# Hand-over of the two PSUM banks between the source-table and destination-table passes of a GNN layer with residual layer norm, general edge path selected

A Trainium2 kernel in raw Bass, reviewed for correctness before it was run.

## The reference

~~~python
import numpy as np
import jax
import jax.numpy as jnp
def _softmax(x, axis=-1):
    return jax.nn.softmax(x, axis=axis)
def _gelu(x):
    return jax.nn.gelu(x, approximate=True)
def _silu(x):
    return jax.nn.silu(x)
def _sigmoid(x):
    return jax.nn.sigmoid(x)
def _layernorm(x, axis=-1, eps=1e-05):
    m = jnp.mean(x, axis=axis, keepdims=True)
    v = jnp.var(x, axis=axis, keepdims=True)
    return (x - m) / jnp.sqrt(v + eps)
def _scatter_add(tgt, idx, src, axis=0):
    return tgt.at[idx].add(src)
def _segment_sum(src, seg, n):
    return jax.ops.segment_sum(src, seg, n)
kernel_name = 'mk_gnn_resnorm_d1_gnn_r8_6c7342'
def setup_inputs(seed: int=0):
    np.random.seed(seed)
    _w = jnp.asarray
    def _rec_inputs():
        import jax
        import jax.numpy as jnp
        _gk = jax.random.key(seed)
        x = -0.0005121 + 1.001 * jax.random.normal(jax.random.fold_in(_gk, 1), (12500, 64), jnp.float32)
        _s = jax.random.randint(jax.random.fold_in(_gk, 2), (100000,), 0, 12500, jnp.int32)
        _d = jax.random.randint(jax.random.fold_in(_gk, 3), (100000,), 0, 12500, jnp.int32)
        _loop = jnp.arange(12500, dtype=jnp.int32)
        src = jnp.concatenate([_s, _d, _loop])
        dst = jnp.concatenate([_d, _s, _loop])
        _o = jnp.argsort(dst, stable=True)
        src = src[_o]
        dst = dst[_o]
        edge_attr_32 = 0.000216709 + 1.00012 * jax.random.normal(jax.random.fold_in(_gk, 12), (212500, 32), jnp.float32)
        return (x, src, dst, edge_attr_32)
    x, src, dst, edge_attr_32 = _rec_inputs()
    def _L0_gnn_setup():
        import jax, jax.numpy as jnp
        import numpy as np
        N_NODES = 6250
        N_EDGES = 100000
        D_NODE = 64
        D_EDGE = 32
        D_HID = 128
        def _mlp(x, W1, b1, W2, b2):
            return jax.nn.relu(x @ W1 + b1) @ W2 + b2
        key = jax.random.key(seed)
        ks = jax.random.split(key, 12)
        inp = {'nodes': jax.random.normal(ks[0], (N_NODES, D_NODE), dtype=jnp.float32), 'row': jax.random.randint(ks[1], (N_EDGES,), 0, N_NODES, dtype=jnp.int32), 'col': jax.random.randint(ks[2], (N_EDGES,), 0, N_NODES, dtype=jnp.int32), 'edge_features': jax.random.normal(ks[3], (N_EDGES, D_EDGE), dtype=jnp.float32)}
        d_in_msg = 2 * D_NODE + D_EDGE
        inp['mW1'] = jax.random.normal(ks[4], (d_in_msg, D_HID), dtype=jnp.float32) / np.sqrt(d_in_msg)
        inp['mb1'] = jnp.zeros((D_HID,), dtype=jnp.float32)
        inp['mW2'] = jax.random.normal(ks[5], (D_HID, D_NODE), dtype=jnp.float32) / np.sqrt(D_HID)
        inp['mb2'] = jnp.zeros((D_NODE,), dtype=jnp.float32)
        d_in_upd = 2 * D_NODE
        inp['uW1'] = jax.random.normal(ks[6], (d_in_upd, D_HID), dtype=jnp.float32) / np.sqrt(d_in_upd)
        inp['ub1'] = jnp.zeros((D_HID,), dtype=jnp.float32)
        inp['uW2'] = jax.random.normal(ks[7], (D_HID, D_NODE), dtype=jnp.float32) / np.sqrt(D_HID)
        inp['ub2'] = jnp.zeros((D_NODE,), dtype=jnp.float32)
        return inp
    _L0_gnn_all = _L0_gnn_setup()
    _L0_gnn_in = {k: v for k, v in _L0_gnn_all.items() if k in ('mW1', 'mb1', 'mW2', 'mb2', 'uW1', 'ub1', 'uW2', 'ub2')}
    del _L0_gnn_all
    return {'x': x, 'src': src, 'dst': dst, 'edge_attr_32': edge_attr_32, 'L0_gnn_mW1': _L0_gnn_in['mW1'], 'L0_gnn_mb1': _L0_gnn_in['mb1'], 'L0_gnn_mW2': _L0_gnn_in['mW2'], 'L0_gnn_mb2': _L0_gnn_in['mb2'], 'L0_gnn_uW1': _L0_gnn_in['uW1'], 'L0_gnn_ub1': _L0_gnn_in['ub1'], 'L0_gnn_uW2': _L0_gnn_in['uW2'], 'L0_gnn_ub2': _L0_gnn_in['ub2']}
def reference(x, src, dst, edge_attr_32, L0_gnn_mW1, L0_gnn_mb1, L0_gnn_mW2, L0_gnn_mb2, L0_gnn_uW1, L0_gnn_ub1, L0_gnn_uW2, L0_gnn_ub2):
    import jax
    import jax.numpy as jnp
    def _L0_gnn_ref(nodes, row, col, edge_features, mW1, mb1, mW2, mb2, uW1, ub1, uW2, ub2):
        import jax, jax.numpy as jnp
        import numpy as np
        N_NODES = 6250
        N_EDGES = 100000
        D_NODE = 64
        D_EDGE = 32
        D_HID = 128
        def _mlp(x, W1, b1, W2, b2):
            return jax.nn.relu(x @ W1 + b1) @ W2 + b2
        msg_in = jnp.concatenate([nodes[row], nodes[col], edge_features], axis=-1)
        messages = _mlp(msg_in, mW1, mb1, mW2, mb2)
        aggregated = jax.ops.segment_sum(messages, col, num_segments=nodes.shape[0])
        upd_in = jnp.concatenate([nodes, aggregated], axis=-1)
        return _mlp(upd_in, uW1, ub1, uW2, ub2)
    x = _layernorm(x + _L0_gnn_ref(x, src, dst, edge_attr_32, L0_gnn_mW1, L0_gnn_mb1, L0_gnn_mW2, L0_gnn_mb2, L0_gnn_uW1, L0_gnn_ub1, L0_gnn_uW2, L0_gnn_ub2), axis=-1)
    return x
_drawn_inputs = setup_inputs
def setup_inputs(seed=0):
    import zlib
    import numpy as np
    out = dict(_drawn_inputs(seed))
    spreads = {'L0_gnn_mb1': (0.0, 0.1),
     'L0_gnn_mb2': (0.0, 0.1),
     'L0_gnn_ub1': (0.0, 0.437),
     'L0_gnn_ub2': (0.0, 0.358)}
    factors = {}
    for name, (base, spread) in spreads.items():
        noise = np.random.default_rng([zlib.crc32(name.encode()), seed]).standard_normal(out[name].shape)
        drawn = base * np.exp(spread * noise) if base else spread * noise
        out[name] = jnp.asarray(drawn.astype(out[name].dtype))
    for name, factor in factors.items():
        out[name] = (out[name] * factor).astype(out[name].dtype)
    return out
~~~

## The kernel before

This version failed with a data race:

~~~text
PsumBankConflict: PSUM bank conflict (core 0): Activation READ(ps_pre0) and the earlier PE WRITE(ps_pre0) both use PSUM bank 2, partitions 0-31, and nothing orders them: the earlier instruction is PE instruction #106 and engine Activation is only synchronized with PE instructions through #100. Two engines may not access one 2048-byte PSUM bank within the same 32-partition quadrant at the same time, reads included and whether or not their bytes overlap (here partitions 0-127 on PE and 0-52 on Activation): the bank is one single-ported RAM per partition and the hardware does not arbitrate. On trn2 the NEFF runs to completion and NRT reports TRAINIUM_NC_ERROR_TYPE_PSUM_COLLISION (NRT_EXEC_COMPLETED_WITH_ERR, code 1004), a colliding read can return corrupted data and a colliding Activation or DVE write is mostly dropped; measured for every pairing of a PE write, an Activation read or write and a DVE read or write in one block, clean across quadrants and across banks. Order the two with a semaphore wait, or put them on different banks. (neuron-cc's scheduler fences such pairs, in a pass concourse does not run; Tile serializes the accesses to each PSUM bank.)
Prior Instruction I-1433 :  PE Matmult out=[dt.float32@ps_pre0_set+384:[[512, 128], [1, 128]]] in=[dt.float32@w_dst_set:[[128, 64], [1, 128]], dt.float32@xdeg_set+3:[[12500, 64], [4, 128]]] start_tensor_calc=True stop_tensor_calc=True tile_size=(64, 128) tile_position=(0, 0)  update:S[rows_made]++1
[cut]
~~~

~~~python
from contextlib import ExitStack
import concourse.bass as bass
from concourse import mybir
F32 = mybir.dt.float32
I32 = mybir.dt.int32
ALU = mybir.AluOpType
ACT = mybir.ActivationFunctionType
AX_X = mybir.AxisListType.X
P = 128
N, E = 12500, 212500
D, DE, H = 64, 32, 128
EPS = 1e-5
TILES = 4
GE = TILES * P
NG = -(-E // GE)
TAIL = E - (NG - 1) * GE
RING = 6
ITERS = NG // RING
REST = NG - ITERS * RING
RE = E - ITERS * RING * GE
ET = -(-E // P)
WIN = P - DE
WMAX = N - WIN
NC = 192
NP = NC // 2
CHUNKS = N // NC
LAST = (N - CHUNKS * NC) // 2
LAG = 7
XC = 4 * P
XN = N // XC
XLAST = (N - XN * XC) // 4
XL = 4
TABLE = [(q, P if q < XN else XLAST) for q in range(XN + 1)]
GR = H + 1
SUM_ROWS = -(-(N + P) // P) * P
assert REST == 2 and TAIL < P and RING % 2 == 0 and 0 < LAST <= NP
assert N == 2 * (CHUNKS * NP + LAST) and N == 4 * (XN * P + XLAST) and CHUNKS > ITERS - LAG
def gnn_kernel(nc, x, xT, srcT, dst, dstT, edgeT, mW1, mb1, mW2T, mb2, uW1, ub1, uW2, ub2, out):
    table_src = nc.dram_tensor("table_src", (N, H), F32, kind="Internal").ap()
    table_dst = nc.dram_tensor("table_dst", (N, H), F32, kind="Internal").ap()
    starts_d = nc.dram_tensor("starts_d", (NG, 1), F32, kind="Internal").ap()
    sums_d = nc.dram_tensor("sums_d", (SUM_ROWS, GR), F32, kind="Internal").ap()
    with ExitStack() as ctx:
        def sb(name, shape, dt=F32):
            return ctx.enter_context(nc.sbuf_tensor(name, shape, dt))
        def pb(name, shape):
            return ctx.enter_context(nc.psum_tensor(name, shape, F32))
        def sem(name):
            return ctx.enter_context(nc.semaphore(name))
        agg = sb("agg", [P, N])
        xdeg = sb("xdeg", [P, N])
        dst_i = sb("dst_i", [P, NG * TILES], I32)
        dst_rel = sb("dst_rel", [P, NG * TILES])
        start_b = sb("start_b", [P, NG])
        start_i = sb("start_i", [1, NG], I32)
        idx = sb("idx", [P, RING, TILES], I32)
        gath = sb("gath", [P, RING, GE])
        onehot = sb("onehot", [P, RING, TILES * WIN])
        lhs = sb("lhs", [P, RING, GE])
        rhs = sb("rhs", [P, RING, H])
        hid = sb("hid", [P, RING, GE])
        deg = sb("deg", [P, RING])
        ident = sb("ident", [P, P])
        iota = sb("iota", [P, WIN])
        ones = sb("ones", [P, P])
        w_src = sb("w_src", [D, H])
        w_dst = sb("w_dst", [D, H])
        mb1b = sb("mb1b", [P, 4, H])
        mw2t = sb("mw2t", [D, H])
        mb2c = sb("mb2c", [D, D + 1])
        uw1b = sb("uw1b", [D, H])
        w_agg = sb("w_agg", [H, H])
        w_x = sb("w_x", [D + 1, H])
        ub1c = sb("ub1c", [H, 1])
        uw2 = sb("uw2", [H, D])
        ub2b = sb("ub2b", [P, 2, D])
        eps = sb("eps", [P, 1])
        upd = sb("upd", [H, NC])
        xrow = sb("xrow", [NP, 2, D])
        y = sb("y", [NP, 2, D])
        yc = sb("yc", [NP, 2, D])
        sq = sb("sq", [NP, 2, D])
        yout = sb("yout", [NP, 2, D])
        stat = sb("stat", [NP, 4, 2])
        low = sb("low", [ITERS, RING])
        high = sb("high", [ITERS, RING])
        late = sb("late", [ITERS, RING])
        bad = sb("bad", [ITERS, 1])
        bound = sb("bound", [ITERS, 1])
        dst_x = sb("dst_x", [1, RE], I32)
        low_x = sb("low_x", [1, REST])
        high_x = sb("high_x", [1, REST])
        late_x = sb("late_x", [1, REST])
        bad_x = sb("bad_x", [1, 1])
        fits = sb("fits", [1, 1], I32)
        dst_s = lhs[0:ITERS, :, :].bitcast(I32)
        rows = (gath, hid)
        g_e = lhs[WIN:P, 0, 0:P]
        g_w = rhs[WIN:P, 0, :]
        g_src = gath[:, 0, 0:H]
        g_dst = gath[:, 1, 0:H]
        g_old = gath[:, 2, 0:GR]
        g_new = gath[:, 3, 0:GR]
        g_h = hid[:, 0, 0:GR]
        g_same = lhs[:, 1, 0:P]
        g_less = lhs[:, 2, 0:P]
        g_tmp = lhs[:, 3, 0:P]
        g_col_b = lhs[:, 4, 0:P]
        g_spare, g_dcol, g_again, g_to = (deg[:, i:i + 1] for i in range(4))
        g_isrc = idx[:, 0, 0:1]
        g_idst = idx[:, 1, 0:1]
        g_iout = idx[:, 2, 0:1]
        ps_turn = [pb(f"ps_turn{i}", [P, GE]) for i in range(2)]
        ps_pre = [pb(f"ps_pre{i}", [P, GE]) for i in range(2)]
        ps_sum = [pb(f"ps_sum{i}", [P, GE]) for i in range(2)]
        ps_node = pb("ps_node", [P, GE])
        ps_iota = pb("ps_iota", [P, GE])
        weights_in = sem("weights_in")
        mb1_in = sem("mb1_in")
        node_w_in = sem("node_w_in")
        edge_w_in = sem("edge_w_in")
        dst_in = sem("dst_in")
        stats_in = sem("stats_in")
        x_in = [sem(f"x_in{i}") for i in range(-(-(XN + 1) // XL))]
        memsets = sem("memsets")
        consts = sem("consts")
        chain = sem("chain")
        rows_made = sem("rows_made")
        rows_out = [sem(f"rows_out{i}") for i in range(2)]
        rows_stored = [sem(f"rows_stored{i}") for i in range(RING)]
        node_w = sem("node_w")
        node_w_out = sem("node_w_out")
        starts_made = sem("starts_made")
        starts_stored = sem("starts_stored")
        starts_in = sem("starts_in")
        bad_made = sem("bad_made")
        bad_summed = sem("bad_summed")
        starts_ready = sem("starts_ready")
        fits_ready = sem("fits_ready")
        iota_up = sem("iota_up")
        cleared = sem("cleared")
        idx_in = [sem(f"idx_in{i}") for i in range(RING)]
        edge_in = [sem(f"edge_in{i}") for i in range(RING)]
        win_in = [sem(f"win_in{i}") for i in range(RING)]
        gathered = [sem(f"gathered{i}") for i in range(RING)]
        onehot_made = sem("onehot_made")
        turned = sem("turned")
        lhs_made = sem("lhs_made")
        pre_made = sem("pre_made")
        hsum_made = sem("hsum_made")
        hid_made = sem("hid_made")
        summed = sem("summed")
        added = sem("added")
        xrow_in = sem("xrow_in")
        upd_pre = sem("upd_pre")
        upd_made = sem("upd_made")
        y_pre = sem("y_pre")
        y_made = sem("y_made")
        var_made = sem("var_made")
        dev_made = sem("dev_made")
        yout_made = sem("yout_made")
        out_stored = sem("out_stored")
        y_step = sem("y_step")
        inv_made = sem("inv_made")
        passed = sem("passed")
        g_consts = sem("g_consts")
        g_step = sem("g_step")
        g_in = sem("g_in")
        g_zero = sem("g_zero")
        g_cleared = sem("g_cleared")
        g_got = sem("g_got")
        g_col = sem("g_col")
        g_mm = sem("g_mm")
        g_ready = sem("g_ready")
        g_comb = sem("g_comb")
        g_done = sem("g_done")
        g_put = sem("g_put")
        g_back = sem("g_back")
        g_turn = sem("g_turn")
        g_copied = sem("g_copied")
        block = ctx.enter_context(nc.Block())
        def after(eng, s, value):
            if not isinstance(value, int) or value > 0:
                eng.wait_ge(s, value)
        def shape(group):
            return (1, TAIL) if isinstance(group, int) and group == NG else (TILES, P)
        def after(eng, s, value):
            if not isinstance(value, int) or value > 0:
                eng.wait_ge(s, value)
        def let(eng):
            eng.sem_inc(passed, 1)
        def cols(start, count):
            return slice(start, start + count) if isinstance(start, int) else bass.ds(start, count)
        def group(it, k, back=0):
            it, k = it + (k - back) // RING, (k - back) % RING
            s = it * RING + k
            return None if isinstance(s, int) and not 0 <= s < NG else (s, it, k)
        def shape(s):
            return (1, TAIL) if isinstance(s, int) and s == NG - 1 else (TILES, P)
        def groups(eng, step, node):
            for k in range(RING):
                step(0, k)
            with eng.Fori(1, LAG) as it:
                for k in range(RING):
                    step(it, k)
            with eng.Fori(LAG, ITERS) as it:
                for k in range(RING):
                    step(it, k)
                    node(it - LAG, k, NP)
            for k in range(REST + 3):
                step(ITERS, k)
            for c in range(ITERS - LAG, CHUNKS + 1):
                for k in range(RING):
                    node(c, k, NP if c < CHUNKS else LAST)
        def all_nodes(eng, node):
            for k in range(RING):
                node(0, k, NP)
            with eng.Fori(1, CHUNKS) as c:
                for k in range(RING):
                    node(c, k, NP)
            for k in range(RING):
                node(CHUNKS, k, LAST)
        def tiles(eng, tile):
            tile(0, P)
            with eng.Fori(1, ET - 1) as t:
                tile(t, P)
            tile(ET - 1, E - (ET - 1) * P)
        def blocks(eng, part):
            part(0, P)
            with eng.Fori(1, N // P) as b:
                part(b, P)
            part(N // P, N % P)
        def stored(eng, phase, k):
            eng.wait_ge(rows_stored[k], 16 * sum(q % RING == k for p in range(phase + 1) for q, _ in TABLE))
        @block.sync
        def _(sp):
            sp.dma_start(w_src[:, :], mW1[0:D, :]).then_inc(weights_in, 16)
            sp.dma_start(w_dst[0:D, :], mW1[D:2 * D, :]).then_inc(weights_in, 16)
            for i in range(len(x_in)):
                at = slice(i * XL * XC, min((i + 1) * XL * XC, N))
                sp.dma_start(xdeg[0:D, at], xT[:, at]).then_inc(x_in[i], 16)
                if i == 0:
                    whole = ITERS // 16 * 16
                    by_iter = dst[0:ITERS * RING * GE].rearrange("(p r n) -> p r n", p=ITERS, r=RING)
                    sp.dma_start(dst_s[0:whole, :, :], by_iter[0:whole, :, :]).then_inc(stats_in, 16)
                    sp.dma_start(dst_s[whole:ITERS, :, :], by_iter[whole:ITERS, :, :]).then_inc(stats_in, 16)
                    sp.dma_start(dst_x[:, :], dst[E - RE:E].rearrange("(a n) -> a n", a=1)).then_inc(stats_in, 16)
            sp.dma_start(dst_i[:, :], dstT).then_inc(dst_in, 16)
            for j in range(4):
                sp.dma_start(mb1b[:, j, :], mb1.broadcast_to([P, H])).then_inc(mb1_in, 16)
            for phase, table in enumerate((table_src, table_dst)):
                for q, m in TABLE:
                    sp.wait_ge(rows_out[phase], q + 1)
                    to = table[q * XC:q * XC + 4 * m, :]
                    sp.dma_start(to.rearrange("(p j) h -> p (j h)", j=4), rows[phase][0:m, q % RING, :]).then_inc(rows_stored[q % RING], 16)
                if phase == 0:
                    for k in range(RING):
                        sp.dma_start(rhs[WIN:P, k, :], mW1[2 * D:, :]).then_inc(edge_w_in, 16)
                    sp.dma_start(mw2t[:, :], mW2T).then_inc(node_w_in, 16)
                    sp.dma_start(mb2c[:, D:D + 1], mb2).then_inc(node_w_in, 16)
                    sp.dma_start(uw1b[:, :], uW1[D:, :]).then_inc(node_w_in, 16)
                    sp.dma_start(w_x[0:D, :], uW1[0:D, :]).then_inc(node_w_in, 16)
                    sp.dma_start(ub1c[:, :], ub1).then_inc(node_w_in, 16)
                    sp.dma_start(uw2[:, :], uW2).then_inc(node_w_in, 16)
                    for j in range(2):
                        sp.dma_start(ub2b[:, j, :], ub2.broadcast_to([P, D])).then_inc(node_w_in, 16)
            sp.wait_ge(starts_ready, 1)
            sp.wait_ge(fits_ready, 1)
            fit = sp.value_load(fits[0:1, 0:1], min_val=0, max_val=1)
            for k in range(RING):
                stored(sp, 1, k)
            def step(it, k):
                if not group(it, k):
                    return
                s, _, _ = group(it, k)
                t, m = shape(s)
                after(sp, gathered[k], it * (16 * TILES))
                sp.dma_start(idx[:, k, :], srcT[:, cols(s * TILES, TILES)]).then_inc(idx_in[k], 16)
                after(sp, pre_made, s - RING + 1)
                sp.dma_start(lhs[WIN:P, k, 0:t * m], edgeT[:, cols(s * GE, t * m)]).then_inc(edge_in[k], 16)
                start = sp.value_load(start_i[0:1, cols(s, 1)], min_val=0, max_val=WMAX)
                sp.dma_start(rhs[0:WIN, k, :], table_dst[bass.ds(start, WIN), :]).then_inc(win_in[k], 16)
            def node(c, k, m):
                at = cols(c * NC, 2 * m)
                if k == 5:
                    after(sp, y_made, c)
                    sp.dma_start(xrow[0:m, :, :], x[at, :].rearrange("(p j) f -> p j f", j=2)).then_inc(xrow_in, 16)
            with sp.If(fit == 2):
                groups(sp, step, node)
            with sp.Else():
                sp.wait_ge(g_zero, 1)
                sp.dma_start(sums_d.rearrange("(r p) g -> p r g", p=P),
                             g_new.rearrange("p (a g) -> p a g", a=1).broadcast_to([P, SUM_ROWS // P, GR])).then_inc(g_cleared, 16)
                def load(t, m):
                    after(sp, g_put, t * 16)
                    let(sp)
                    sp.dma_start(g_isrc[0:m, :], srcT[0:m, cols(t, 1)], allow_slow_non_contiguous=True).then_inc(g_in, 16)
                    sp.dma_start(g_idst[0:m, :], dstT[0:m, cols(t, 1)], allow_slow_non_contiguous=True).then_inc(g_in, 16)
                    sp.dma_start(g_e[:, 0:m], edgeT[:, cols(t * P, m)]).then_inc(g_in, 16)
                tiles(sp, load)
                sp.wait_ge(g_put, 16 * ET)
                def back(b, m):
                    after(sp, g_turn, b)
                    sp.dma_start(g_old[0:m, :], sums_d[cols(b * P, m), :]).then_inc(g_back, 16)
                blocks(sp, back)
                all_nodes(sp, node)
            sp.wait_ge(out_stored, 16 * (CHUNKS + 1))
        @block.gpsimd
        def _(pool):
            def then(n, ins):
                ins.then_inc(consts, 1)
                pool.wait_ge(consts, n)
            then(1, nc.gpsimd.memset(ones[:, :], 1.0))
            then(2, nc.gpsimd.memset(ident[:, :], 1.0))
            then(3, nc.gpsimd.affine_select(out=ident[:, :], in_=ident[:, :], compare_op=ALU.is_equal, fill=0.0, base=0,
                                            pattern=[[-1, P]], channel_multiplier=1))
            then(4, nc.gpsimd.iota(iota[:, :], [[1, WIN]], base=0, channel_multiplier=0,
                                   allow_small_or_imprecise_dtypes=True))
            then(5, nc.gpsimd.iota(bound[:, :], [[0, 1]], base=NC * (2 - LAG), channel_multiplier=NC,
                                   allow_small_or_imprecise_dtypes=True))
            then(6, nc.gpsimd.memset(mb2c[:, 0:D], 0.0))
            then(7, nc.gpsimd.memset(eps[:, :], EPS))
            nc.gpsimd.memset(agg[:, :], 0.0).then_inc(cleared, 1)
            pool.wait_ge(cleared, 1)
            nc.gpsimd.memset(xdeg[D:D + 1, :], 0.0).then_inc(cleared, 1)
            pool.wait_ge(cleared, 2)
            pool.wait_ge(starts_made, 2)
            loop = ITERS * RING
            pool.dma_start(starts_d[0:loop, :].rearrange("(p n) a -> p (n a)", p=ITERS), low[:, :]).then_inc(starts_stored, 16)
            pool.dma_start(starts_d[loop:NG, :].rearrange("n a -> a n"), low_x[:, :]).then_inc(starts_stored, 16)
            pool.wait_ge(starts_stored, 32)
            pool.dma_start(start_b[:, :], starts_d.rearrange("n a -> a n").broadcast_to([P, NG])).then_inc(starts_in, 16)
            pool.wait_ge(fits_ready, 1)
            fit = pool.value_load(fits[0:1, 0:1], min_val=0, max_val=1)
            for k in range(RING):
                stored(pool, 0, k)
            def step(it, k):
                if not group(it, k):
                    return
                s, _, _ = group(it, k)
                t, m = shape(s)
                pool.wait_ge(idx_in[k], it * 16 + 16)
                after(pool, hsum_made, s - RING + 1)
                let(pool)
                for j in range(t):
                    pool.indirect_dma_start(gath[0:m, k, j * H:(j + 1) * H], None, table_src,
                                            bass.IndirectOffsetOnAxis(ap=idx[0:m, k, j:j + 1], axis=0)).then_inc(gathered[k], 16)
            with pool.If(fit == 2):
                groups(pool, step, lambda c, k, m: None)
            with pool.Else():
                for k in range(RING):
                    stored(pool, 1, k)
                nc.gpsimd.memset(g_less, 1.0).then_inc(memsets, 1)
                pool.wait_ge(memsets, 1)
                nc.gpsimd.affine_select(out=g_less, in_=g_less, compare_op=ALU.is_gt, fill=0.0, base=0,
                                        pattern=[[-1, P]], channel_multiplier=1).then_inc(g_consts, 1)
                nc.gpsimd.iota(g_spare, [[0, 1]], base=N, channel_multiplier=1,
                               allow_small_or_imprecise_dtypes=True).then_inc(g_consts, 1)
                pool.wait_ge(g_cleared, 16)
                def tile(t, m):
                    pool.wait_ge(g_in, t * 48 + 48)
                    after(pool, g_put, t * 16)
                    let(pool)
                    for got, table, ix in ((g_src, table_src, g_isrc), (g_dst, table_dst, g_idst), (g_old, sums_d, g_idst)):
                        pool.indirect_dma_start(got[0:m, :], None, table,
                                                bass.IndirectOffsetOnAxis(ap=ix[0:m, :], axis=0)).then_inc(g_got, 16)
                    pool.wait_ge(g_done, t + 1)
                    let(pool)
                    pool.indirect_dma_start(sums_d, bass.IndirectOffsetOnAxis(ap=g_iout[0:m, :], axis=0),
                                            g_new[0:m, :], None).then_inc(g_put, 16)
                tiles(pool, tile)
        @block.tensor
        def _(pe):
            pe.wait_ge(weights_in, 32)
            def make_rows(phase):
                for q, m in TABLE:
                    pe.wait_ge(x_in[q // XL], 16)
                    if phase and q < 2:
                        pe.wait_ge(rows_out[0], len(TABLE) - 1 + q)
                    else:
                        after(pe, rows_out[phase], q - 1)
                    for j in range(4):
                        mm = nc.tensor.matmul(ps_pre[q % 2][0:m, j * H:(j + 1) * H], xdeg[0:D, q * XC + j:q * XC + 4 * m:4],
                                              (w_src, w_dst)[phase][:, :], start=True, stop=True)
                    mm.then_inc(rows_made, 1)
            make_rows(0)
            pe.wait_ge(bad_made, 2)
            pe.wait_ge(consts, 7)
            nc.tensor.matmul(ps_turn[0][0:1, 0:1], bad[:, :], ones[0:ITERS, 0:1], start=True, stop=False)
            nc.tensor.matmul(ps_turn[0][0:1, 0:1], bad_x[:, :], ones[0:1, 0:1], start=False, stop=True).then_inc(bad_summed, 1)
            make_rows(1)
            pe.wait_ge(node_w_in, 16 * 8)
            nc.tensor.matmul(ps_node[:, 0:H], mw2t[:, :], uw1b[:, :], start=True, stop=True)
            nc.tensor.matmul(ps_node[0:D + 1, H:2 * H], mb2c[:, :], uw1b[:, :], start=True, stop=True).then_inc(node_w, 1)
            pe.wait_ge(fits_ready, 1)
            pe.wait_ge(rows_out[1], len(TABLE))
            pe.wait_ge(edge_w_in, 16 * RING)
            fit = pe.value_load(fits[0:1, 0:1], min_val=0, max_val=1)
            def turn(s, it, k):
                t, m = shape(s)
                pe.wait_ge(onehot_made, s + 1)
                after(pe, lhs_made, s - 1)
                for j in range(t):
                    mm = nc.tensor.transpose(ps_turn[k % 2][0:WIN, j * P:j * P + m],
                                             onehot[0:m, k, j * WIN:(j + 1) * WIN], ident[0:m, 0:m])
                mm.then_inc(turned, 1)
            def pre(s, it, k):
                t, m = shape(s)
                pe.wait_ge(lhs_made, s + 1)
                pe.wait_ge(edge_in[k], it * 16 + 16)
                pe.wait_ge(win_in[k], it * 16 + 16)
                after(pe, hsum_made, s - 1)
                for j in range(t):
                    mm = nc.tensor.matmul(ps_pre[k % 2][0:m, j * H:(j + 1) * H], lhs[:, k, j * P:j * P + m], rhs[:, k, :],
                                          start=True, stop=True)
                mm.then_inc(pre_made, 1)
            def summing(s, it, k):
                t, m = shape(s)
                pe.wait_ge(hid_made, s + 1)
                after(pe, added, 2 * (s - 1))
                for j in range(t):
                    nc.tensor.matmul(ps_sum[k % 2][:, 0:WIN], hid[0:m, k, j * H:(j + 1) * H],
                                     onehot[0:m, k, j * WIN:(j + 1) * WIN], start=(j == 0), stop=(j == t - 1))
                nc.tensor.matmul(ps_sum[k % 2][:, P:P + WIN], deg[0:WIN, k:k + 1].broadcast_to([WIN, P]), ident[0:WIN, 0:WIN],
                                 start=True, stop=True).then_inc(summed, 1)
            def step(it, k):
                for back, stage in ((0, turn), (1, pre), (2, summing)):
                    if group(it, k, back):
                        stage(*group(it, k, back))
            def node(c, k, m, general=False):
                if k == 0:
                    if general:
                        pe.wait_ge(g_copied, 2 * (N // P + 1))
                        after(pe, y_made, c)
                    else:
                        last = c * RING + (LAG - 1) * RING
                        pe.wait_ge(added, 2 * NG if isinstance(c, int) else 2 * last)
                        after(pe, y_made, c)
                    if isinstance(c, int) or not general:
                        pe.wait_ge(node_w_out, 2)
                    at = cols(c * NC, 2 * m)
                    nc.tensor.matmul(ps_node[:, 0:2 * m], w_agg[:, :], agg[:, at], start=True, stop=False)
                    nc.tensor.matmul(ps_node[:, 0:2 * m], w_x[:, :], xdeg[0:D + 1, at], start=False, stop=True).then_inc(upd_pre, 1)
                if k == 1:
                    pe.wait_ge(upd_made, c + 1)
                    for j in range(2):
                        mm = nc.tensor.matmul(ps_node[0:m, 2 * P + j * D:2 * P + (j + 1) * D], upd[:, j:2 * m:2], uw2[:, :],
                                              start=True, stop=True)
                    mm.then_inc(y_pre, 1)
            with pe.If(fit == 2):
                groups(pe, step, node)
            with pe.Else():
                def tile(t, m):
                    pe.wait_ge(g_in, t * 48 + 48)
                    pe.wait_ge(g_col, t + 1)
                    nc.tensor.matmul(ps_pre[0][0:m, 0:H], g_e[:, 0:m], g_w, start=True, stop=True)
                    nc.tensor.transpose(ps_turn[0][0:m, 0:m], g_col_b[0:m, 0:m], ident[0:m, 0:m]).then_inc(g_mm, 1)
                    pe.wait_ge(g_ready, t + 1)
                    nc.tensor.matmul(ps_sum[0][0:m, 0:GR], g_same[0:m, 0:m], g_h[0:m, :], start=True, stop=True).then_inc(g_comb, 1)
                tiles(pe, tile)
                def part(b, m):
                    pe.wait_ge(g_back, b * 16 + 16)
                    after(pe, g_copied, 2 * b)
                    nc.tensor.transpose(ps_turn[0][:, 0:m], g_old[0:m, 0:H], ident[0:m, 0:m])
                    nc.tensor.transpose(ps_turn[1][0:D + 1, 0:m], g_old[0:m, GR - D - 1:GR], ident[0:m, 0:m]).then_inc(g_turn, 1)
                blocks(pe, part)
                all_nodes(pe, lambda c, k, m: node(c, k, m, True))
        @block.scalar
        def _(act):
            for q, m in TABLE:
                act.wait_ge(rows_made, q + 1)
                after(act, rows_stored[q % RING], q // RING * 16)
                nc.scalar.copy(rows[0][0:m, q % RING, :], ps_pre[q % 2][0:m, :]).then_inc(rows_out[0], 1)
            act.wait_ge(node_w, 1)
            nc.scalar.copy(w_agg[:, :], ps_node[:, 0:H]).then_inc(node_w_out, 1)
            nc.scalar.copy(w_x[D:D + 1, :], ps_node[D:D + 1, H:2 * H]).then_inc(node_w_out, 1)
            act.wait_ge(fits_ready, 1)
            fit = act.value_load(fits[0:1, 0:1], min_val=0, max_val=1)
            def copy_turned(s, it, k):
                t, m = shape(s)
                act.wait_ge(turned, s + 1)
                after(act, summed, s - RING + 1)
                nc.scalar.activation(lhs[0:WIN, k, 0:t * m], ps_turn[k % 2][0:WIN, 0:t * m], ACT.Copy,
                                     accum_out=deg[0:WIN, k:k + 1]).then_inc(lhs_made, 1)
            def relu(s, it, k):
                t, m = shape(s)
                act.wait_ge(hsum_made, s + 1)
                h = hid[0:m, k, 0:t * H]
                nc.scalar.activation(h, h, ACT.Relu).then_inc(hid_made, 1)
            def step(it, k):
                for back, stage in ((0, copy_turned), (1, relu)):
                    if group(it, k, back):
                        stage(*group(it, k, back))
            def node(c, k, m):
                if k == 0:
                    act.wait_ge(upd_pre, c + 1)
                    after(act, y_pre, c)
                    nc.scalar.activation(upd[:, 0:2 * m], ps_node[:, 0:2 * m], ACT.Relu, bias=ub1c[:, 0:1]).then_inc(upd_made, 1)
                if k == 3:
                    act.wait_ge(var_made, c + 1)
                    nc.scalar.activation(stat[0:m, 3, :], stat[0:m, 2, :], ACT.Sqrt, bias=eps[0:m, 0:1], scale=1.0 / D).then_inc(dev_made, 1)
                if k == 5:
                    act.wait_ge(yout_made, c + 1)
                    act.dma_start(out[cols(c * NC, 2 * m), :].rearrange("(p j) f -> p j f", j=2),
                                  yout[0:m, :, :]).then_inc(out_stored, 16)
            with act.If(fit == 2):
                groups(act, step, node)
            with act.Else():
                def part(b, m):
                    act.wait_ge(g_turn, b + 1)
                    at = cols(b * P, m)
                    nc.scalar.copy(agg[:, at], ps_turn[0][:, 0:m]).then_inc(g_copied, 1)
                    nc.scalar.copy(xdeg[D:D + 1, at], ps_turn[1][D:D + 1, 0:m]).then_inc(g_copied, 1)
                act.wait_ge(cleared, 2)
                blocks(act, part)
                all_nodes(act, node)
        @block.vector
        def _(dve):
            steps = [0]
            def link(ins):
                steps[0] += 1
                ins.then_inc(chain, 1)
                dve.wait_ge(chain, steps[0])
            dve.wait_ge(consts, 7)
            dve.wait_ge(stats_in, 48)
            nc.vector.tensor_reduce(low[:, :], dst_s, AX_X, ALU.min)
            link(nc.vector.tensor_reduce(high[:, :], dst_s, AX_X, ALU.max))
            for g, (a, b) in enumerate(((0, GE), (GE, RE))):
                nc.vector.tensor_reduce(low_x[:, g:g + 1], dst_x[:, a:b], AX_X, ALU.min)
                link(nc.vector.tensor_reduce(high_x[:, g:g + 1], dst_x[:, a:b], AX_X, ALU.max))
            sets = ((low[:, :], high[:, :], late[:, :], bad[:, :], bound[:, 0:1]),
                    (low_x[:, :], high_x[:, :], late_x[:, :], bad_x[:, :], float(NC * (ITERS + 2 - LAG))))
            for lo, hi, la, ba, bd in sets:
                link(nc.vector.tensor_scalar(lo, lo, float(WMAX), None, ALU.min))
                link(nc.vector.tensor_tensor(hi, hi, lo, ALU.subtract))
                nc.vector.tensor_scalar(hi, hi, float(WIN - 1), 0.0, ALU.subtract, ALU.max)
                link(nc.vector.tensor_scalar(la, lo, bd, -1.0, ALU.subtract, ALU.mult))
                link(nc.vector.tensor_scalar(la, la, 0.0, None, ALU.max))
                link(nc.vector.tensor_tensor(hi, hi, la, ALU.add))
                nc.vector.tensor_reduce(ba, hi, AX_X, ALU.add).then_inc(bad_made, 1)
            dve.sem_inc(starts_made, 2)
            dve.wait_ge(starts_in, 16)
            dve.wait_ge(dst_in, 16)
            link(nc.vector.tensor_copy(dst_rel[:, :], dst_i[:, :]))
            nc.vector.tensor_copy(start_i[:, :], start_b[0:1, :])
            by_group = dst_rel[:, :].rearrange("p (s t) -> p s t", t=TILES)
            starts = start_b[:, :].rearrange("p (s a) -> p s a", a=1)
            link(nc.vector.tensor_tensor(by_group, by_group, starts.broadcast_to([P, NG, TILES]), ALU.subtract))
            link(nc.vector.tensor_copy(ps_iota[:, 0:WIN], iota[:, :]))
            dve.sem_inc(starts_ready, 1)
            dve.wait_ge(bad_summed, 1)
            nc.vector.tensor_scalar(fits[:, :], ps_turn[0][0:1, 0:1], 0.0, None, ALU.is_equal).then_inc(fits_ready, 1)
            dve.wait_ge(mb1_in, 64)
            for q, m in TABLE:
                dve.wait_ge(rows_made, len(TABLE) + q + 1)
                if q >= RING:
                    dve.wait_ge(rows_stored[q % RING], 16 * (sum(r % RING == q % RING for r, _ in TABLE) + q // RING))
                nc.vector.tensor_tensor(rows[1][0:m, q % RING, :].rearrange("p (j h) -> p j h", j=4),
                                        ps_pre[q % 2][0:m, :].rearrange("p (j h) -> p j h", j=4), mb1b[0:m, :, :],
                                        ALU.add).then_inc(rows_out[1], 1)
            dve.wait_ge(fits_ready, 1)
            fit = dve.value_load(fits[0:1, 0:1], min_val=0, max_val=1)
            def onehots(s, it, k):
                t, m = shape(s)
                after(dve, summed, s - RING + 1)
                to = onehot[0:m, k, 0:t * WIN].rearrange("p (t w) -> p t w", t=t)
                at = dst_rel[0:m, cols(s * TILES, t)].rearrange("p (t a) -> p t a", a=1)
                nums = ps_iota[0:m, 0:WIN].rearrange("p (a w) -> p a w", a=1)
                nc.vector.tensor_tensor(to, nums.broadcast_to([m, t, WIN]), at.broadcast_to([m, t, WIN]),
                                        ALU.is_equal).then_inc(onehot_made, 1)
            def add_gathered(s, it, k):
                t, m = shape(s)
                dve.wait_ge(pre_made, s + 1)
                dve.wait_ge(gathered[k], it * (16 * TILES) + 16 * t)
                after(dve, summed, s - RING + 1)
                nc.vector.tensor_tensor(hid[0:m, k, 0:t * H], ps_pre[k % 2][0:m, 0:t * H], gath[0:m, k, 0:t * H],
                                        ALU.add).then_inc(hsum_made, 1)
            def add_sums(s, it, k):
                dve.wait_ge(summed, s + 1)
                after(dve, added, 2 * s)
                start = dve.value_load(start_i[0:1, cols(s, 1)], min_val=0, max_val=WMAX)
                at = bass.ds(start, WIN)
                nc.vector.tensor_tensor(agg[:, at], agg[:, at], ps_sum[k % 2][:, 0:WIN], ALU.add).then_inc(added, 1)
                nc.vector.tensor_tensor(xdeg[D:D + 1, at], xdeg[D:D + 1, at], ps_sum[k % 2][D:D + 1, P:P + WIN],
                                        ALU.add).then_inc(added, 1)
            def step(it, k):
                for back, stage in ((0, onehots), (1, add_gathered), (3, add_sums)):
                    if group(it, k, back):
                        stage(*group(it, k, back))
            def node(c, k, m):
                whole = [m, 2, D]
                if k == 2:
                    dve.wait_ge(y_pre, c + 1)
                    dve.wait_ge(xrow_in, c * 16 + 16)
                    after(dve, yout_made, c)
                    nc.vector.tensor_tensor(y[0:m, :, :], ps_node[0:m, 2 * P:2 * P + 2 * D].rearrange("p (j f) -> p j f", j=2),
                                            xrow[0:m, :, :], ALU.add).then_inc(y_step, 1)
                    dve.wait_ge(y_step, c * 5 + 1)
                    nc.vector.tensor_tensor(y[0:m, :, :], y[0:m, :, :], ub2b[0:m, :, :], ALU.add).then_inc(y_step, 1)
                    dve.wait_ge(y_step, c * 5 + 2)
                    nc.vector.tensor_reduce(stat[0:m, 0, :], y[0:m, :, :], AX_X, ALU.add).then_inc(y_step, 1)
                    dve.wait_ge(y_step, c * 5 + 3)
                    nc.vector.tensor_scalar(stat[0:m, 1, :], stat[0:m, 0, :], 1.0 / D, None, ALU.mult).then_inc(y_step, 1)
                    dve.wait_ge(y_step, c * 5 + 4)
                    mean = stat[0:m, 1, :].rearrange("p (j a) -> p j a", a=1)
                    nc.vector.tensor_tensor(yc[0:m, :, :], y[0:m, :, :], mean.broadcast_to(whole), ALU.subtract).then_inc(y_step, 1)
                    dve.wait_ge(y_step, c * 5 + 5)
                    nc.vector.tensor_tensor(sq[0:m, :, :], yc[0:m, :, :], yc[0:m, :, :], ALU.mult).then_inc(y_made, 1)
                    dve.wait_ge(y_made, c + 1)
                    nc.vector.tensor_reduce(stat[0:m, 2, :], sq[0:m, :, :], AX_X, ALU.add).then_inc(var_made, 1)
                if k == 4:
                    dve.wait_ge(dev_made, c + 1)
                    after(dve, out_stored, c * 16)
                    nc.vector.reciprocal(stat[0:m, 0, :], stat[0:m, 3, :]).then_inc(inv_made, 1)
                    dve.wait_ge(inv_made, c + 1)
                    inv = stat[0:m, 0, :].rearrange("p (j a) -> p j a", a=1)
                    nc.vector.tensor_tensor(yout[0:m, :, :], yc[0:m, :, :], inv.broadcast_to(whole), ALU.mult).then_inc(yout_made, 1)
            dve.wait_ge(cleared, 2)
            dve.wait_ge(node_w_in, 16 * 8)
            with dve.If(fit == 2):
                groups(dve, step, node)
            with dve.Else():
                for k in range(RING):
                    stored(dve, 1, k)
                nc.vector.memset(g_new, 0.0).then_inc(g_zero, 1)
                link(nc.vector.memset(g_h[:, H:GR], 1.0))
                dve.wait_ge(g_consts, 2)
                dve.wait_ge(g_cleared, 16)
                def tile(t, m):
                    def then(ins, n):
                        ins.then_inc(g_step, 1)
                        dve.wait_ge(g_step, t * 10 + n)
                    dve.wait_ge(g_in, t * 48 + 48)
                    then(nc.vector.tensor_copy(g_dcol[0:m, :], g_idst[0:m, :]), 1)
                    nc.vector.tensor_copy(g_col_b[0:m, :], g_dcol[0:m, :].broadcast_to([m, P])).then_inc(g_col, 1)
                    dve.wait_ge(g_mm, t + 1)
                    then(nc.vector.tensor_scalar(g_same[0:m, 0:m], ps_turn[0][0:m, 0:m], g_dcol[0:m, :], None, ALU.is_equal), 2)
                    then(nc.vector.tensor_tensor(g_tmp[0:m, 0:m], g_same[0:m, 0:m], g_less[0:m, 0:m], ALU.mult), 3)
                    then(nc.vector.tensor_reduce(g_again[0:m, :], g_tmp[0:m, 0:m], AX_X, ALU.max), 4)
                    then(nc.vector.tensor_tensor(g_to[0:m, :], g_spare[0:m, :], g_dcol[0:m, :], ALU.subtract), 5)
                    then(nc.vector.tensor_tensor(g_to[0:m, :], g_to[0:m, :], g_again[0:m, :], ALU.mult), 6)
                    then(nc.vector.tensor_tensor(g_iout[0:m, :], g_to[0:m, :], g_dcol[0:m, :], ALU.add), 7)
                    dve.wait_ge(g_got, t * 48 + 48)
                    then(nc.vector.tensor_tensor(g_h[0:m, 0:H], g_src[0:m, :], g_dst[0:m, :], ALU.add), 8)
                    then(nc.vector.tensor_tensor(g_h[0:m, 0:H], g_h[0:m, 0:H], ps_pre[0][0:m, 0:H], ALU.add), 9)
                    then(nc.vector.tensor_scalar(g_h[0:m, 0:H], g_h[0:m, 0:H], 0.0, None, ALU.max), 10)
                    dve.sem_inc(g_ready, 1)
                    dve.wait_ge(g_comb, t + 1)
                    nc.vector.tensor_tensor(g_new[0:m, :], g_old[0:m, :], ps_sum[0][0:m, 0:GR], ALU.add).then_inc(g_done, 1)
                tiles(dve, tile)
                all_nodes(dve, node)
def kernel(**inputs):
    import numpy as _np
    import concourse.bacc as _bacc
    from concourse import mybir as _mybir
    from concourse.bass_utils import run_bass_kernel_spmd as _run
    given = {name: _np.asarray(a) for name, a in inputs.items()}
    def by_tile(a):
        return _np.pad(a, (0, NG * GE - E)).reshape(NG * TILES, P).T
    w = {name[len("L0_gnn_"):]: a for name, a in given.items() if name.startswith("L0_gnn_")}
    laid = [
        given["x"], given["x"].T, by_tile(given["src"]), given["dst"], by_tile(given["dst"]), given["edge_attr_32"].T,
        w["mW1"], w["mb1"].reshape(1, H), w["mW2"].T, w["mb2"].reshape(D, 1),
        w["uW1"], w["ub1"].reshape(H, 1), w["uW2"], w["ub2"].reshape(1, D),
    ]
    names = ["x", "xT", "srcT", "dst", "dstT", "edgeT", "mW1", "mb1", "mW2T", "mb2", "uW1", "ub1", "uW2", "ub2"]
    nc = _bacc.Bacc("TRN2", target_bir_lowering=False, num_devices=1)
    arrays, args = {}, []
    for name, a in zip(names, laid):
        a = _np.ascontiguousarray(a)
        arrays[f"in_{name}_dram"] = a
        args.append(nc.dram_tensor(f"in_{name}_dram", a.shape, _mybir.dt.from_np(a.dtype), kind="ExternalInput").ap())
    args.append(nc.dram_tensor("out_0_dram", (N, D), F32, kind="ExternalOutput").ap())
    gnn_kernel(nc, *args)
    r = _run(nc, [arrays], core_ids=[0])
    return r.results[0]["out_0_dram"]
~~~

## The change

The kernel projects every node twice with TensorE and stores two DRAM tables. ScalarE evacuates the source table and VectorE evacuates the destination table and adds the message bias. Both passes share the banks `ps_pre[0]` and `ps_pre[1]`, so the first two matmul groups of the second pass wait until ScalarE has counted all 25 chunks of the first. With `fit == 2` as the branch condition, all engines take the general path: it gathers both tables per 128 edges, combines edges of equal destination with a matmul, read-modify-writes a DRAM sum table, and then runs the node update and the layer norm.

~~~diff
--- before.py
+++ after.py
@@ -375,9 +375,9 @@
             def make_rows(phase):
                 for q, m in TABLE:
                     pe.wait_ge(x_in[q // XL], 16)
                     if phase and q < 2:
-                        pe.wait_ge(rows_out[0], len(TABLE) - 1 + q)
+                        pe.wait_ge(rows_out[0], len(TABLE))
                     else:
                         after(pe, rows_out[phase], q - 1)
                     for j in range(4):
                         mm = nc.tensor.matmul(ps_pre[q % 2][0:m, j * H:(j + 1) * H], xdeg[0:D, q * XC + j:q * XC + 4 * m:4],
~~~

## The check

The check is the build for the chip, then a run in the instruction-level simulator with its race detector on. The run must end, and the outputs must be finite and agree with the reference within bounds. The ways it can end:

A. it passes
B. a data race: two accesses to the same memory (SBUF, PSUM or DRAM) that nothing orders, a PSUM bank conflict among them
C. a semaphore race: a wait that different increments can meet, or an increment or clear that is not ordered with a wait and can change what the wait sees
D. deadlock or hang: instructions wait on each other for ever, whether the build finds the cycle, the simulator stops, or the run times out
E. NaN or inf turns up in an output or on the way
F. wrong values: finite, but they differ from the reference by more than the check allows
G. a read of memory that was never written or still holds another tile's data, or an access out of bounds
H. the build refuses the kernel: no space, an operand or instruction that the hardware rules do not allow, or a check of the builder such as low-precision accumulation
I. the chip stops the program with an error

## The review, before the run

**Constants.** `NG`=416, `TAIL`=20, `ITERS`=69, `TABLE` has 25 entries (the last has 53 rows), `ET`=1661, `CHUNKS`=65, `LAST`=10. `fits` holds 0 or 1, so `fit == 2` is never true and every engine takes its Else branch.

**Changed wait.**
- Chunk 24 is even, so the last ScalarE reader of `ps_pre[0]` is the 25th increment of `rows_out[0]`. The old wait of 24 missed it.
- `pe.wait_ge(rows_out[0], len(TABLE))` asks for 25, which covers chunk 24 on bank 0 and chunk 23 on bank 1.
- From q=2, `after(pe, rows_out[phase], q - 1)` covers the VectorE read of q-2.
- There is no cycle. ScalarE's 25 copies need only phase-0 matmuls and phase-0 stores.

**Other setup.**
- `ps_turn[0]` is read for `fits` before `fits_ready`, which PE waits for.
- `node_w_in` gets 8 DMAs against a wait of 128.
- `ps_node` is protected by `node_w_out`.
- `gath` and `hid` are separate staging buffers, and their reuse waits on `rows_stored`.

**General loop, per tile t.**
- SP loads after `g_put >= 16t`. The put follows `g_done`, which follows `g_got`, `g_mm` and `g_comb`. This orders reuse of `idx`, `g_e`, `g_old`, `g_new` and `g_iout`.
- `g_in` and `g_got` gain 48 per tile, and no two tiles overlap on them.
- `g_step` gains exactly 10.
- The `sums_d` gather waits for the previous put. The clear is awaited through `g_cleared`.
- PE writes `ps_pre[0]` and `ps_turn[0]`, VectorE reads them after `g_mm`, and PE resumes on `g_ready`. `ps_sum[0]` is guarded by `g_comb`. No bank is open to two engines.

**Indices and initialised data.**
- Duplicates go to row N+p, at most 12627, below `SUM_ROWS`=12672. Scatter rows are unique.
- The clear covers 99×128 rows, and the tables cover 12288+212=12500 rows.
- The last tile has m=20 and the last block m=84.

**Read-back and nodes.**
- There are 98 blocks, and `g_copied` reaches 196, as PE expects.
- The second transpose starts at column 64, so the degree lands on partition 64, the row that `xdeg[D:D+1]` needs.
- Chunks 0 to 65 give `out_stored` 16×66. `y_step` gains 5 per chunk.
- `ps_node` passes PE → ScalarE → PE → VectorE → PE through `upd_pre`, `upd_made`, `y_pre` and `y_made`.

**Numerics.** All accumulation is fp32. `w_agg` equals mW2·uW1[D:], and row D of `w_x` times the degree carries mb2. Variance is the centred square sum over 64, with epsilon as the Sqrt bias. This matches the reference.

**Least trusted place.** Before the branch, GpSimd runs `stored(pool, 0, k)`.
- For k=0 it waits for `rows_stored[0] >= 80`, five phase-0 stores.
- SP may already have issued phase-1 chunk 0 on that semaphore. Its issue does not wait for chunk 24's store to complete, so the value 80 could come from a mixture of the two.
- The Trainium skill's DMA page warns that two DMAs in flight on one semaphore can satisfy an intermediate wait early.
- In the branch taken, nothing depends on this wait: `stored(pool, 1, k)` waits for the complete total before any gather. Data is therefore safe, and only a strict semaphore check would object.
- The VectorE waits of 80 and above in phase 1 need every increment issued so far, so they are unambiguous.

**Smaller doubts.** `g_in` and `g_got` climb to 79,728, which assumes wide semaphore counters. The serial loop of 1661 tiles is long to simulate.

The repaired bank hand-over is complete, and every data path of the general branch has an ordering edge.

A 52%, B 7%, C 25%, D 7%, E 1%, F 3%, G 2%, H 2%, I 1%.

Forecast: A

## The result

The version failed with a semaphore race.

~~~text
SemaphoreRace: SP (I-134) increments semaphore 119:rows_stored0 from 80 to 96 and is not ordered after Pool (I-859)'s wait for it >= 80, which can be met by SP (I-118) (incremented it to 80) and also by this update: on hardware the wait may pass after either.
~~~

## The repair

A later version passed the same check. Against the failing version:

~~~diff
--- before.py
+++ after.py
@@ -127,7 +127,7 @@
         chain = sem("chain")
         rows_made = sem("rows_made")
         rows_out = [sem(f"rows_out{i}") for i in range(2)]
-        rows_stored = [sem(f"rows_stored{i}") for i in range(RING)]
+        rows_stored = [[sem(f"rows_stored{p}_{i}") for i in range(RING)] for p in range(2)]
         node_w = sem("node_w")
         node_w_out = sem("node_w_out")
         starts_made = sem("starts_made")
@@ -165,10 +165,14 @@
         passed = sem("passed")
         g_consts = sem("g_consts")
         g_step = sem("g_step")
-        g_in = sem("g_in")
+        g_isrc_in = sem("g_isrc_in")
+        g_idst_in = sem("g_idst_in")
+        g_e_in = sem("g_e_in")
         g_zero = sem("g_zero")
         g_cleared = sem("g_cleared")
-        g_got = sem("g_got")
+        g_src_got = sem("g_src_got")
+        g_dst_got = sem("g_dst_got")
+        g_old_got = sem("g_old_got")
         g_col = sem("g_col")
         g_mm = sem("g_mm")
         g_ready = sem("g_ready")
@@ -230,10 +234,19 @@
             with eng.Fori(1, N // P) as b:
                 part(b, P)
             part(N // P, N % P)
-        def stored(eng, phase, k):
-            eng.wait_ge(rows_stored[k], 16 * sum(q % RING == k for p in range(phase + 1) for q, _ in TABLE))
+        def stored(eng, phase):
+            for k in range(RING):
+                eng.wait_ge(rows_stored[phase][k], 16 * sum(q % RING == k for q, _ in TABLE))
+        def store_rows(eng, phase, q, m):
+            eng.wait_ge(rows_out[phase], q + 1)
+            to = (table_src, table_dst)[phase][q * XC:q * XC + 4 * m, :]
+            eng.dma_start(to.rearrange("(p j) h -> p (j h)", j=4),
+                          rows[phase][0:m, q % RING, :]).then_inc(rows_stored[phase][q % RING], 16)
         @block.sync
         def _(sp):
+            def load_idx(s, it, k):
+                after(sp, gathered[k], it * (16 * TILES))
+                sp.dma_start(idx[:, k, :], srcT[:, cols(s * TILES, TILES)]).then_inc(idx_in[k], 16)
             sp.dma_start(w_src[:, :], mW1[0:D, :]).then_inc(weights_in, 16)
             sp.dma_start(w_dst[0:D, :], mW1[D:2 * D, :]).then_inc(weights_in, 16)
             for i in range(len(x_in)):
@@ -248,34 +261,31 @@
             sp.dma_start(dst_i[:, :], dstT).then_inc(dst_in, 16)
             for j in range(4):
                 sp.dma_start(mb1b[:, j, :], mb1.broadcast_to([P, H])).then_inc(mb1_in, 16)
-            for phase, table in enumerate((table_src, table_dst)):
-                for q, m in TABLE:
-                    sp.wait_ge(rows_out[phase], q + 1)
-                    to = table[q * XC:q * XC + 4 * m, :]
-                    sp.dma_start(to.rearrange("(p j) h -> p (j h)", j=4), rows[phase][0:m, q % RING, :]).then_inc(rows_stored[q % RING], 16)
-                if phase == 0:
-                    for k in range(RING):
-                        sp.dma_start(rhs[WIN:P, k, :], mW1[2 * D:, :]).then_inc(edge_w_in, 16)
-                    sp.dma_start(mw2t[:, :], mW2T).then_inc(node_w_in, 16)
-                    sp.dma_start(mb2c[:, D:D + 1], mb2).then_inc(node_w_in, 16)
-                    sp.dma_start(uw1b[:, :], uW1[D:, :]).then_inc(node_w_in, 16)
-                    sp.dma_start(w_x[0:D, :], uW1[0:D, :]).then_inc(node_w_in, 16)
-                    sp.dma_start(ub1c[:, :], ub1).then_inc(node_w_in, 16)
-                    sp.dma_start(uw2[:, :], uW2).then_inc(node_w_in, 16)
-                    for j in range(2):
-                        sp.dma_start(ub2b[:, j, :], ub2.broadcast_to([P, D])).then_inc(node_w_in, 16)
+            for q, m in TABLE:
+                store_rows(sp, 0, q, m)
+            for k in range(RING):
+                sp.dma_start(rhs[WIN:P, k, :], mW1[2 * D:, :]).then_inc(edge_w_in, 16)
+            sp.dma_start(mw2t[:, :], mW2T).then_inc(node_w_in, 16)
+            sp.dma_start(mb2c[:, D:D + 1], mb2).then_inc(node_w_in, 16)
+            sp.dma_start(uw1b[:, :], uW1[D:, :]).then_inc(node_w_in, 16)
+            sp.dma_start(w_x[0:D, :], uW1[0:D, :]).then_inc(node_w_in, 16)
+            sp.dma_start(ub1c[:, :], ub1).then_inc(node_w_in, 16)
+            sp.dma_start(uw2[:, :], uW2).then_inc(node_w_in, 16)
+            for j in range(2):
+                sp.dma_start(ub2b[:, j, :], ub2.broadcast_to([P, D])).then_inc(node_w_in, 16)
+            for k in range(RING):
+                load_idx(k, 0, k)
             sp.wait_ge(starts_ready, 1)
             sp.wait_ge(fits_ready, 1)
             fit = sp.value_load(fits[0:1, 0:1], min_val=0, max_val=1)
-            for k in range(RING):
-                stored(sp, 1, k)
+            stored(sp, 1)
             def step(it, k):
                 if not group(it, k):
                     return
                 s, _, _ = group(it, k)
                 t, m = shape(s)
-                after(sp, gathered[k], it * (16 * TILES))
-                sp.dma_start(idx[:, k, :], srcT[:, cols(s * TILES, TILES)]).then_inc(idx_in[k], 16)
+                if not (isinstance(it, int) and it == 0):
+                    load_idx(s, it, k)
                 after(sp, pre_made, s - RING + 1)
                 sp.dma_start(lhs[WIN:P, k, 0:t * m], edgeT[:, cols(s * GE, t * m)]).then_inc(edge_in[k], 16)
                 start = sp.value_load(start_i[0:1, cols(s, 1)], min_val=0, max_val=WMAX)
@@ -292,11 +302,14 @@
                 sp.dma_start(sums_d.rearrange("(r p) g -> p r g", p=P),
                              g_new.rearrange("p (a g) -> p a g", a=1).broadcast_to([P, SUM_ROWS // P, GR])).then_inc(g_cleared, 16)
                 def load(t, m):
+                    if isinstance(t, int) and t == 0:
+                        for k in range(RING):
+                            sp.wait_ge(idx_in[k], 16)
                     after(sp, g_put, t * 16)
                     let(sp)
-                    sp.dma_start(g_isrc[0:m, :], srcT[0:m, cols(t, 1)], allow_slow_non_contiguous=True).then_inc(g_in, 16)
-                    sp.dma_start(g_idst[0:m, :], dstT[0:m, cols(t, 1)], allow_slow_non_contiguous=True).then_inc(g_in, 16)
-                    sp.dma_start(g_e[:, 0:m], edgeT[:, cols(t * P, m)]).then_inc(g_in, 16)
+                    sp.dma_start(g_isrc[0:m, :], srcT[0:m, cols(t, 1)], allow_slow_non_contiguous=True).then_inc(g_isrc_in, 16)
+                    sp.dma_start(g_idst[0:m, :], dstT[0:m, cols(t, 1)], allow_slow_non_contiguous=True).then_inc(g_idst_in, 16)
+                    sp.dma_start(g_e[:, 0:m], edgeT[:, cols(t * P, m)]).then_inc(g_e_in, 16)
                 tiles(sp, load)
                 sp.wait_ge(g_put, 16 * ET)
                 def back(b, m):
@@ -332,8 +345,7 @@
             pool.dma_start(start_b[:, :], starts_d.rearrange("n a -> a n").broadcast_to([P, NG])).then_inc(starts_in, 16)
             pool.wait_ge(fits_ready, 1)
             fit = pool.value_load(fits[0:1, 0:1], min_val=0, max_val=1)
-            for k in range(RING):
-                stored(pool, 0, k)
+            stored(pool, 0)
             def step(it, k):
                 if not group(it, k):
                     return
@@ -348,8 +360,7 @@
             with pool.If(fit == 2):
                 groups(pool, step, lambda c, k, m: None)
             with pool.Else():
-                for k in range(RING):
-                    stored(pool, 1, k)
+                stored(pool, 1)
                 nc.gpsimd.memset(g_less, 1.0).then_inc(memsets, 1)
                 pool.wait_ge(memsets, 1)
                 nc.gpsimd.affine_select(out=g_less, in_=g_less, compare_op=ALU.is_gt, fill=0.0, base=0,
@@ -358,12 +369,14 @@
                                allow_small_or_imprecise_dtypes=True).then_inc(g_consts, 1)
                 pool.wait_ge(g_cleared, 16)
                 def tile(t, m):
-                    pool.wait_ge(g_in, t * 48 + 48)
+                    pool.wait_ge(g_isrc_in, t * 16 + 16)
+                    pool.wait_ge(g_idst_in, t * 16 + 16)
                     after(pool, g_put, t * 16)
                     let(pool)
-                    for got, table, ix in ((g_src, table_src, g_isrc), (g_dst, table_dst, g_idst), (g_old, sums_d, g_idst)):
+                    for got, table, ix, done in ((g_src, table_src, g_isrc, g_src_got), (g_dst, table_dst, g_idst, g_dst_got),
+                                                 (g_old, sums_d, g_idst, g_old_got)):
                         pool.indirect_dma_start(got[0:m, :], None, table,
-                                                bass.IndirectOffsetOnAxis(ap=ix[0:m, :], axis=0)).then_inc(g_got, 16)
+                                                bass.IndirectOffsetOnAxis(ap=ix[0:m, :], axis=0)).then_inc(done, 16)
                     pool.wait_ge(g_done, t + 1)
                     let(pool)
                     pool.indirect_dma_start(sums_d, bass.IndirectOffsetOnAxis(ap=g_iout[0:m, :], axis=0),
@@ -451,7 +464,7 @@
                 groups(pe, step, node)
             with pe.Else():
                 def tile(t, m):
-                    pe.wait_ge(g_in, t * 48 + 48)
+                    pe.wait_ge(g_e_in, t * 16 + 16)
                     pe.wait_ge(g_col, t + 1)
                     nc.tensor.matmul(ps_pre[0][0:m, 0:H], g_e[:, 0:m], g_w, start=True, stop=True)
                     nc.tensor.transpose(ps_turn[0][0:m, 0:m], g_col_b[0:m, 0:m], ident[0:m, 0:m]).then_inc(g_mm, 1)
@@ -469,8 +482,10 @@
         def _(act):
             for q, m in TABLE:
                 act.wait_ge(rows_made, q + 1)
-                after(act, rows_stored[q % RING], q // RING * 16)
+                after(act, rows_stored[0][q % RING], q // RING * 16)
                 nc.scalar.copy(rows[0][0:m, q % RING, :], ps_pre[q % 2][0:m, :]).then_inc(rows_out[0], 1)
+            for q, m in TABLE:
+                store_rows(act, 1, q, m)
             act.wait_ge(node_w, 1)
             nc.scalar.copy(w_agg[:, :], ps_node[:, 0:H]).then_inc(node_w_out, 1)
             nc.scalar.copy(w_x[D:D + 1, :], ps_node[D:D + 1, H:2 * H]).then_inc(node_w_out, 1)
@@ -553,8 +568,7 @@
             dve.wait_ge(mb1_in, 64)
             for q, m in TABLE:
                 dve.wait_ge(rows_made, len(TABLE) + q + 1)
-                if q >= RING:
-                    dve.wait_ge(rows_stored[q % RING], 16 * (sum(r % RING == q % RING for r, _ in TABLE) + q // RING))
+                after(dve, rows_stored[1][q % RING], q // RING * 16)
                 nc.vector.tensor_tensor(rows[1][0:m, q % RING, :].rearrange("p (j h) -> p j h", j=4),
                                         ps_pre[q % 2][0:m, :].rearrange("p (j h) -> p j h", j=4), mb1b[0:m, :, :],
                                         ALU.add).then_inc(rows_out[1], 1)
@@ -620,8 +634,7 @@
             with dve.If(fit == 2):
                 groups(dve, step, node)
             with dve.Else():
-                for k in range(RING):
-                    stored(dve, 1, k)
+                stored(dve, 1)
                 nc.vector.memset(g_new, 0.0).then_inc(g_zero, 1)
                 link(nc.vector.memset(g_h[:, H:GR], 1.0))
                 dve.wait_ge(g_consts, 2)
@@ -630,7 +643,7 @@
                     def then(ins, n):
                         ins.then_inc(g_step, 1)
                         dve.wait_ge(g_step, t * 10 + n)
-                    dve.wait_ge(g_in, t * 48 + 48)
+                    dve.wait_ge(g_idst_in, t * 16 + 16)
                     then(nc.vector.tensor_copy(g_dcol[0:m, :], g_idst[0:m, :]), 1)
                     nc.vector.tensor_copy(g_col_b[0:m, :], g_dcol[0:m, :].broadcast_to([m, P])).then_inc(g_col, 1)
                     dve.wait_ge(g_mm, t + 1)
@@ -640,7 +653,8 @@
                     then(nc.vector.tensor_tensor(g_to[0:m, :], g_spare[0:m, :], g_dcol[0:m, :], ALU.subtract), 5)
                     then(nc.vector.tensor_tensor(g_to[0:m, :], g_to[0:m, :], g_again[0:m, :], ALU.mult), 6)
                     then(nc.vector.tensor_tensor(g_iout[0:m, :], g_to[0:m, :], g_dcol[0:m, :], ALU.add), 7)
-                    dve.wait_ge(g_got, t * 48 + 48)
+                    for got in (g_src_got, g_dst_got, g_old_got):
+                        dve.wait_ge(got, t * 16 + 16)
                     then(nc.vector.tensor_tensor(g_h[0:m, 0:H], g_src[0:m, :], g_dst[0:m, :], ALU.add), 8)
                     then(nc.vector.tensor_tensor(g_h[0:m, 0:H], g_h[0:m, 0:H], ps_pre[0][0:m, 0:H], ALU.add), 9)
                     then(nc.vector.tensor_scalar(g_h[0:m, 0:H], g_h[0:m, 0:H], 0.0, None, ALU.max), 10)
~~~

## Why

**The lines.** Both table passes store through the same six semaphores. SP issues each store with `.then_inc(rows_stored[q % RING], 16)`, in phase 0 and again in phase 1. Before the branch, Pool waits for the phase-0 subtotal only: `for k in range(RING): stored(pool, 0, k)`.

**The arithmetic.** `TABLE` has 25 chunks and `RING` is 6. Semaphore 0 therefore serves q = 0, 6, 12, 18 and 24, which gives 5 × 16 = 80 in phase 0. Phase-1 chunk 0 takes it from 80 to 96. These are the two updates in the message: I-118 is the phase-0 store of q = 24, and I-134 is the phase-1 store of q = 0.

**No edge from Pool to I-134.** That store waits for `rows_out[1]` ≥ 1, which VectorE raises. VectorE waits for `rows_made` ≥ 26, and PE gets there after `pe.wait_ge(rows_out[0], len(TABLE))`. Nothing in that chain is signalled by Pool after its wait. Pool reaches its wait after `fits_ready`, which is also where VectorE goes on to phase 1.

**No edge from the end of I-118 either.** In phase 1, VectorE consults `rows_stored` only under `if q >= RING:`. I-134 can be issued while I-118 is still in flight. Pool's ≥ 80 can then be met with the help of either store. By the same count, k = 1 to 5 have the pattern at 64 and 80. The tool printed only k = 0.

The other waits on these semaphores are sound. ScalarE's waits and VectorE's waits for q ≥ 6 each gate the store that would raise the count next. The `stored(…, 1, k)` waits ask for the final total.

The fault was in the version before as well. That run stopped at the PSUM conflict at the start of phase 1.

**The repair.** `rows_stored` becomes one list per phase: `rows_stored{p}_{i}`. `stored` waits on `rows_stored[phase][k]` for that phase's own total, and `store_rows`, ScalarE's wait and VectorE's wait use the matching list. Pool's 80 is now the last value its semaphore ever takes, so only all five phase-0 stores can meet it. This cures the ambiguity; it does not merely hide it.

**Not needed for this message.**
- Phase-1 stores move from SP to ScalarE's queue.
- `load_idx` for the first six groups is hoisted ahead of the branch. The `idx_in` waits in `load` follow from that, because `g_isrc`, `g_idst` and `g_iout` live in `idx`.
- `g_in` and `g_got` are split in three. In the failing version each wait asked for all 48 of its tile, and the next tile's increments came only after `g_put`.

Semaphores that several DMAs share and that are awaited at their full total, such as `weights_in` and `node_w_in`, remain in the version that passes.

**Not settled.** No run shows whether the old `g_in` and `g_got` would have drawn a report of their own. Splitting them also lowers their peak from 79,728 to 26,576, and nothing shown says whether that mattered. No run shown splits `rows_stored` alone.

## On a chip

By the Trainium skill's "DMA: Bandwidth & Descriptors", two DMAs in flight on one semaphore can satisfy an intermediate wait early, so Pool's wait could really pass before chunk 24 of `table_src` has landed. By the code, no wrong data follows in this version: the branch taken waits for the full total in `stored(pool, 1, k)` before any gather. Even under `fit == 2` the gathers wait for `idx_in`, which SP raises only after its own full wait, so here in practice only the checker objects.

## The review in hindsight

The review found the exact place. It named `stored(pool, 0, k)` as the least trusted line, counted 80 for k = 0, and said that the value "could come from a mixture of the two". It then forecast A and left C at 25%.

The step that went wrong is "Data is therefore safe, and only a strict semaphore check would object." The first half holds. The second half was treated as a way out, although the check runs with the race detector on, and a semaphore race is a failure whether or not data is damaged.

The question to settle was whether any edge leads from Pool's wait, or from the end of I-118, to SP's phase-1 chunk 0. Following `rows_out[1]` back through VectorE's `rows_made` wait and PE's `rows_out[0]` wait reaches no signal that Pool gives after that wait (its earlier ones, `consts` and `starts_in`, come before it), and nothing on the way waits for I-118 to complete, so the pattern is certain from the code. The closing sentence, that every data path "has an ordering edge", answers a different question and did not close the suspicion.

## What to carry to other kernels

When one semaphore counts DMAs of two passes, look at every wait for the first pass's subtotal. Check that the second pass's first increment is ordered after that wait or after the end of all the first pass's DMAs on that semaphore, or that the wait asks for the final total. If none of these holds, one cure is to give each pass its own semaphore, as the repair did, and check any wait below that semaphore's total in the same way. Judge such a wait by its increments, not by whether a later wait makes the data safe: the race check fails it either way.
